# A change to a kernel

A Trainium2 kernel in raw Bass. Each change is traced through the code before it is run; then its result is given, and at the end why.

## The inputs

From the reference program:

~~~python
kernel_name = 'mk_prb_d1_jaxref_r4_eb16c9'
_drawn_inputs = setup_inputs
def setup_inputs(seed: int=0):
    np.random.seed(seed)
    _w = jnp.asarray
    def _L0_attn_setup():
        import jax, jax.numpy as jnp
        import numpy as np
        D_MODEL = 256
        STATE_DIM = 64
        BATCH = 4
        SEQ_LEN = 1024
        key = jax.random.key(seed)
        k_u, k_B, k_C = jax.random.split(key, 3)
        u = jax.random.normal(k_u, (BATCH, SEQ_LEN, D_MODEL), dtype=jnp.float32)
        log_lambda = jnp.linspace(2.94, 4.6, STATE_DIM, dtype=jnp.float32)
        B_w = jax.random.normal(k_B, (STATE_DIM, D_MODEL), dtype=jnp.float32) / np.sqrt(D_MODEL)
        C_w = jax.random.normal(k_C, (D_MODEL, STATE_DIM), dtype=jnp.float32) / np.sqrt(STATE_DIM)
        D = jnp.ones((D_MODEL,), dtype=jnp.float32)
        return {'u': u, 'log_lambda': log_lambda, 'B_w': B_w, 'C_w': C_w, 'D': D}
    _L0_attn_in = _L0_attn_setup()
    def _L0_ffn_setup():
        import jax, jax.numpy as jnp
        import numpy as np
        B, S, D, E, F = (4, 512, 256, 8, 1024)
        MIN_CAPACITY = 4
        def _make_waff():
            g = D // E
            scale = E / D
            w = np.zeros((E, D), np.float32)
            for i in range(E):
                w[i, i * g:(i + 1) * g] = scale
            return jnp.asarray(w)
        key = jax.random.key(seed)
        ks = jax.random.split(key, 6)
        inputs = jax.random.normal(ks[0], (B, S, D), dtype=jnp.float32)
        W1 = jax.random.normal(ks[1], (E, D, F), dtype=jnp.float32) * (1.0 / np.sqrt(D))
        b1 = jnp.zeros((E, F), dtype=jnp.float32)
        W2 = jax.random.normal(ks[2], (E, F, D), dtype=jnp.float32) * (1.0 / np.sqrt(F))
        b2 = jnp.zeros((E, D), dtype=jnp.float32)
        return {'inputs': inputs, 'waff': _make_waff(), 'W1': W1, 'b1': b1, 'W2': W2, 'b2': b2, 'affinity_threshold': jnp.float32(0.5)}
    _L0_ffn_in = _L0_ffn_setup()
    _d = {'L0_attn_u': _L0_attn_in['u'], 'L0_attn_log_lambda': _L0_attn_in['log_lambda'], 'L0_attn_B_w': _L0_attn_in['B_w'], 'L0_attn_C_w': _L0_attn_in['C_w'], 'L0_attn_D': _L0_attn_in['D'], 'L0_ffn_waff': _L0_ffn_in['waff'], 'L0_ffn_W1': _L0_ffn_in['W1'], 'L0_ffn_b1': _L0_ffn_in['b1'], 'L0_ffn_W2': _L0_ffn_in['W2'], 'L0_ffn_b2': _L0_ffn_in['b2'], 'L0_ffn_affinity_threshold': _L0_ffn_in['affinity_threshold']}
    _x0 = _d['L0_attn_u']
    _d['L0_attn_u'] = jax.random.normal(jax.random.fold_in(jax.random.key(seed), 1), (16, 512, 256), dtype=_x0.dtype)
    del _x0
    return _d
def setup_inputs(seed=0):
    import zlib
    import numpy as np
    out = dict(_drawn_inputs(seed))
    spreads = {'L0_attn_D': (1.0, 0.2), 'L0_ffn_b1': (0.0, 0.302), 'L0_ffn_b2': (0.0, 0.1)}
    factors = {}
    for name, (base, spread) in spreads.items():
        noise = np.random.default_rng([zlib.crc32(name.encode()), seed]).standard_normal(out[name].shape)
        drawn = base * np.exp(spread * noise) if base else spread * noise
        out[name] = jnp.asarray(drawn.astype(out[name].dtype))
    for name, factor in factors.items():
        out[name] = (out[name] * factor).astype(out[name].dtype)
    return out
~~~

## The kernel

This version passes the check below. Parts that the changes do not touch are left out, as marked.

~~~python
import concourse.bass as bass
from concourse import mybir
from contextlib import ExitStack
F32 = mybir.dt.float32
F16 = mybir.dt.float16
I32 = mybir.dt.int32
ACT = mybir.ActivationFunctionType
ALU = mybir.AluOpType
AX = mybir.AxisListType
P = 128
def moe_ssm_kernel(nc, u, log_lambda, B_w, C_w, D_w, waff, W1, b1, W2, b2, threshold, out, xn_dram, base_dram, num_dram):
    B, S, D = u.shape
    N = B_w.shape[0]
    E, _, F = W1.shape
    Q = S // P
    T = B * Q
    TE = T * E
    TOKENS = B * S
    K = D // P
    C = F // P
    W = 2 * P
    NT = TOKENS // W + E - 1
    NS = 2 * NT
    PAIRS = B // 2
    UW = K * F
    NE = N + E
    QD = Q * D
    assert N == 64 and B * E == P and K * F == C * D and PAIRS == E and NT % 2 == 1
    EPS = 1e-5
    XS = 2.0 ** 11
    NEAR = -(2.0 ** -25)
    UNITS = 2 * E
    LATE = 4
    EARLY = UNITS - LATE
    PEEL = 8
    u_v = u.rearrange("b (p q) d -> p b (q d)", q=Q)
    xn_v = xn_dram.rearrange("(b p q) d -> p b (q d)", p=P, q=Q)
    base_v = base_dram.rearrange("(b p q) d -> p b (q d)", p=P, q=Q)
# ... lines 39 to 45 stand in the diff
            return ctx.enter_context(nc.sbuf_tensor(name, [rows, cols], dt))
        def sem(name):
            return ctx.enter_context(nc.semaphore(name))
        def part(t, off, n):
            return t[:, off:off + n]
        area = sb("area", 4 * E * UW // 2)
        ring = sb("ring", 4 * UW)
        work = sb("work", 10 * QD)
        ident = sb("ident", P)
        ones = sb("ones", P)
        iota_f = sb("iota_f", NT + 1)
        iota16 = sb("iota16", P, F16)
        slot_val = sb("slot_val", B)
# ... lines 59 to 65 left out
        lam = sb("lam", 4)
# ... lines 67 to 70 left out
        exps = sb("exps", UNITS, I32)
# ... lines 72 to 75 left out
        wsum = sb("wsum", UNITS + 2)
        wmax = sb("wmax", UNITS)
        scale_w = sb("scale_w", UNITS)
# ... lines 79 to 90 left out
        search, cnt = small[:, 64:72], small[:, 72:80]
# ... lines 92 to 105 left out
        TG = T // 4
        PLANE = TG * NS // 2
        lo16 = part(area, (UNITS - 4) * UW, T * P // 2).bitcast(F16).rearrange("p (t l) -> p t l", l=P)
        plane_at = (UNITS - 2) * UW
        assert T * P // 2 <= 2 * UW and 3 * PLANE <= UW
        raw = [part(ring, n * UW, UW) for n in range(4)]
# ... lines 112 to 114 left out
        g_bc = part(work, 4 * QD, E * D)
        o = 4 * QD + E * D
        a_rows, eq_rows, key_hi, oh, aff, rden = [part(work, o + n * TE, TE) for n in range(6)]
        planes = [part(area, plane_at + n * PLANE, PLANE) for n in range(3)] + [part(work, o + 4 * TE, PLANE)]
        planes = [x.bitcast(F16).rearrange("p (t j) -> p t j", j=NS) for x in planes]
# ... lines 120 to 124 left out
        hi16, low16 = hi_f.bitcast(F16)[:, 0:T], lo_f.bitcast(F16)[:, 0:T]
# ... lines 126 to 130 left out
        scan_e, pos4, gap, pick = [part(work, n * TE, TE) for n in range(4)]
        pos_i, hi_i, lo_i = [part(work, 2 * TE + n * T, T).bitcast(I32) for n in range(3)]
        tcmp = part(work, 3 * TE, NT * E)
        key_i = part(work, 3 * TE, TE).bitcast(I32)
        stats = aff[:, 0:T * 6]
# ... lines 136 to 147 stand in the diff
        o = 3 * UW
        st_b = ring[0:N, o:o + D]
        st_c = ring[:, o + D:o + D + K * N].rearrange("p (k n) -> p k n", k=K)
        st_w = ring[0:E, o + 2 * D:o + 3 * D]
        st_b2 = ring[0:E, o + 3 * D:o + 4 * D]
        watsq = ring[:, o + 4 * D:o + 4 * D + K * E]
        iota_i = ring[:, o + 5 * D:o + 5 * D + P].bitcast(I32)
        st_b1 = ring[0:E * C, o + 6 * D:o + 6 * D + P]
# ... lines 156 to 170 left out
        ps_bu1 = psum("ps_bu1", S)
        ps_y = psum("ps_y", QD)
        ps_num = psum("ps_num", TE)
        ps_g = psum("ps_g", TE)
        ps_bu = [ps_bu0, ps_bu1]
        ps_h = [ps_t[:, 0:512], ps_t[:, 512:1024], ps_y[:, 0:512], ps_y[:, 512:1024]]
        CQ = C // 4
        QW = CQ * W
        ps_x = [ps_num, ps_g]
        ps_o = ps_bu
        s = {n: sem(n) for n in (
            "p_early", "p_late", "consts", "pe_const", "dve_const", "act_const", "lam_exp",
            "x_in0", "x_in1", "x_in2", "x_in3", "x_in4", "x_in5", "x_in6", "x_in7", "x_in8",
            "w_in0", "w_in1", "w_in2", "w_in3", "w_late",
# ... lines 185 to 194 stand in the diff
        def zero_out(i):
            return [ps_g[:, 0:2 * D], ps_t[:, S:S + 2 * D], ps_y[:, 0:2 * D], ps_y[:, 2 * D:4 * D]][i]
# ... lines 197 to 200 left out
        def wait(eng, sm, v):
            if not (isinstance(v, int) and v <= 0):
                eng.wait_ge(sm, v)
        def every_q(x, q):
# ... lines 205 to 210 stand in the diff
            eng.wait_ge(s["xt_ok"], K * (2 * i + 2))
        def home_free(eng, n):
            if n >= EARLY:
# ... lines 214 to 219 left out
        def _(sp):
            def u_in(i):
                sp.dma_start(xu_cols(i).rearrange("p (b c) -> p b c", b=2), u_v[:, 2 * i:2 * i + 2, :]).then_inc(s[f"x_in{i + 1}"], 16)
            def raw_in(n):
                e, w = unit(n)
                if n == 14:
                    sp.wait_ge(s["wsum_ok"], EARLY)
                    sp.wait_ge(s["wscale_ok"], EARLY)
                elif n == 15:
                    sp.wait_ge(base_out[7], 16)
                elif n >= 4:
                    sp.wait_ge(s["wlo_ok"], n - 3)
                    wait(sp, s["g_pe"], n - 4 - E + 1)
                if w == 0:
                    sp.dma_start(raw_at(n).rearrange("p (k f) -> p k f", k=K), w1_v[e]).then_inc(w_in[n % 4], 16)
                else:
                    sp.dma_start(raw_at(n).rearrange("p (c d) -> p c d", c=C), w2_v[e]).then_inc(w_in[n % 4], 16)
            def xn_store(i):
                sp.wait_ge(s["xn_ok"], 2 * i + 2)
                sp.dma_start(xn_v[:, 2 * i:2 * i + 2, :], xn_cols(i).rearrange("p (b c) -> p b c", b=2)).then_inc(xn_out[i], 16)
# ... lines 240 to 255 stand in the diff
            u_in(2)
            raw_in(0)
            u_in(3)
            raw_in(1)
            u_in(4)
            raw_in(2)
# ... lines 262 to 264 left out
            xn_store(0)
            sp.wait_ge(s["pe_const"], 2)
            sp.wait_ge(s["consts"], 2)
# ... lines 268 to 316 stand in the diff
                    sp.wait_ge(s["wlo_ok"], n)
                sp.dma_start(raw_late.rearrange("p (c d) -> p c d", c=C), w2_v[unit(n)[0]]).then_inc(s["w_late"], 16)
        @block.gpsimd
        def _(pool):
            g = nc.gpsimd
            link_n = [0]
            def link(ins):
                link_n[0] += 1
                ins.then_inc(s["r_pool"], 1)
                pool.wait_ge(s["r_pool"], link_n[0])
# ... lines 327 to 330 left out
            g.memset(ones[:], 1.0).then_inc(s["consts"], 1)
# ... lines 332 to 342 left out
            def gate(before):
                wait(pool, s["gates"], before)
                g.tensor_tensor(cnt[:, 5:6], ones[:, 0:1], ones[:, 0:1], ALU.add).then_inc(s["gates"], 1)
            pool.wait_ge(s["p_late"], 4 * 16)
            for b in range(B):
                pool.wait_ge(s["xn_ok"], b + 1)
                wait(pool, s["dx_ok"], 2 * b)
                g.tensor_tensor(dxn.rearrange("p (q d) -> p q d", q=Q), xn_(b).rearrange("p (q d) -> p q d", q=Q),
                                d_bc[:].rearrange("p (a d) -> p a d", a=1).to_broadcast([P, Q, D]),
# ... lines 352 to 362 stand in the diff
                g.tensor_tensor(c_bc[:, :], c_bc[:, :], g_bc[:, e * D:(e + 1) * D], ALU.add).then_inc(s["c_ok"], 1)
# ... lines 364 to 370 left out
            pool.wait_ge(s["idx_ok"], 1)
            bound = pool.to_reg(TOKENS - 1)
            def is_tile(j):
                return not isinstance(j, int) or 0 <= j < NT
            def step(m, r, gate_no):
                t_out, t_base = m - 5, m - 3
                if is_tile(m):
                    wait(pool, s["f_xt"], m - 1)
# ... lines 379 to 383 left out
                    for h in range(2):
                        g.indirect_dma_start(out=xg[r % 2][:, h * D:(h + 1) * D], out_offset=None, in_=xn_dram,
                                             in_offset=bass.IndirectOffsetOnAxis(
                                                 ap=idx_x[:, 2 * r + h:2 * r + h + 1], axis=0),
                                             bounds_check=bound, oob_is_err=False).then_inc(gx[r % 2], 16)
# ... lines 389 to 403 left out
                if is_tile(t_base):
# ... lines 405 to 407 left out
                    for h in range(2):
                        g.indirect_dma_start(out=bg[rb % 2][:, h * D:(h + 1) * D], out_offset=None, in_=base_dram,
                                             in_offset=bass.IndirectOffsetOnAxis(
                                                 ap=idx_b[:, 2 * rb + h:2 * rb + h + 1], axis=0),
                                             bounds_check=bound, oob_is_err=False).then_inc(gb[rb % 2], 16)
# ... lines 413 to 434 left out
        def _(act):
            a = nc.scalar
            act.dma_start(st_b, B_w).then_inc(s["p_early"], 16)
            act.dma_start(st_w, waff).then_inc(s["p_early"], 16)
            act.dma_start(st_c, C_w.rearrange("(k p) n -> p k n", p=P)).then_inc(s["p_early"], 16)
            act.dma_start(lam[0:N, 0:1], log_lambda).then_inc(s["p_early"], 16)
            act.dma_start(d_bc[:, :], D_w.partition_broadcast(P)).then_inc(s["p_late"], 16)
# ... lines 442 to 449 stand in the diff
                a.activation(rstd[:, cols], ve[:, cols], ACT.Sqrt).then_inc(s["std"], 1)
            def normal(b):
                act.wait_ge(s["rstd_ok"], b // 2 + 1)
                for q in range(Q):
                    t = b * Q + q
                    last = a.activation(xn_(b)[:, q * D:(q + 1) * D], xu_(b)[:, q * D:(q + 1) * D], ACT.Identity,
                                        scale=rstd[:, t:t + 1], bias=nmr[:, t:t + 1])
                last.then_inc(s["xn_ok"], 1)
            def turned(b):
                for k in range(K):
                    act.wait_ge(s["xt_ok"], K * b + k + 1)
                    wait(act, s["bu_ok"], b - 1)
                    a.copy(xnt[b % 2][:, k, :], ps_t[:, k * S:(k + 1) * S]).then_inc(s["xt_out"], 1)
            def weight_sum(n):
                act.wait_ge(w_in[n % 4], 16 * (n // 4 + 1))
                wait(act, s["wsum_ok"], n)
# ... lines 466 to 472 stand in the diff
                if i == 0:
                    act.wait_ge(s["g_pe"], E)
                    act.wait_ge(s["wsum_ok"], EARLY + 1)
                a.copy(g_bc[:, 2 * i * D:(2 * i + 2) * D], zero_out(i)).then_inc(s["g_out"], 1)
            deviation(0)
# ... lines 478 to 485 stand in the diff
                if b + 1 < B:
# ... lines 487 to 489 left out
                if b == 1:
                    act.wait_ge(s["b1_ok"], 1)
                    a.activation(small[:, 0:E], ps_g[:, 0:E], ACT.Sqrt).then_inc(s["act_const"], 1)
                    a.activation(gelu_b[:, :], b1t[:, :], ACT.Gelu).then_inc(s["gelu_ok"], 1)
# ... lines 494 to 510 stand in the diff
                chain[0] += 1
                ins.then_inc(s["search"], 1)
                act.wait_ge(s["search"], chain[0])
            def find(keys, digits, found, between):
                for n in range(digits):
                    then(a.activation(signs, keys, ACT.Sign, bias=bias, accum_out=total))
                    then(a.activation(above, total, ACT.Sign, bias=shift))
# ... lines 518 to 535 stand in the diff
                    act.wait_ge(s["f_h"], (j - 1) * 4)
                a.activation(xhi[p].rearrange("p k t -> p (k t)"), ps_x[p][:, 0:K * W], ACT.Copy,
                             scale=XS).then_inc(s["f_xhi"], 1)
            def hidden(j):
                e = act.value_load(tile_expert[0:1, bass.ds(j, 1)], min_val=0, max_val=E - 1)
                for qt in range(4):
# ... lines 542 to 544 left out
                    for c in range(qt * CQ, (qt + 1) * CQ):
# ... lines 546 to 561 stand in the diff
                for p in range(2):
                    step(i * 2 + p, p)
            hidden(NT - 1)
# ... lines 565 to 579 stand in the diff
                    wait(pe, s["xt_out"], K * (b - 1) + k + 1)
                    for q in range(Q):
# ... lines 582 to 587 stand in the diff
                for k in range(K):
                    last = t.matmul(ps_bu[b % 2][0:NE, :], bwk[:, k, :], xnt[b % 2][:, k, :], start=(k == 0), stop=(k == K - 1))
                last.then_inc(s["bu_ok"], 1)
            def routed(b):
                pe.wait_ge(s["scan_ok"], b + 1)
                for q in range(Q):
                    last = t.transpose(ps_num[:, q * P + b * E:q * P + (b + 1) * E], every_q(hs[b % 2][N:NE, :], q),
                                       ident[N:NE, N:NE])
                last.then_inc(s["num_ok"], 1)
            def states_out(b):
                pe.wait_ge(s["scan_ok"], b + 1)
                wait(pe, s["base_ok"], b)
                for q in range(Q):
# ... lines 601 to 622 stand in the diff
            pe.wait_ge(s["xt_out"], K * B)
            for q in range(Q):
                last = t.transpose(every_q(ps_t[:, 0:S], q), aff[:, q * P:(q + 1) * P], ident[:])
            last.then_inc(s["rows_t"], 1)
            pe.wait_ge(s["affsum_ok"], 1)
            t.matmul(ps_t[:, S:S + 1], ones[:], small[:, 16:17], start=True, stop=True).then_inc(s["aff_t"], 1)
# ... lines 629 to 632 left out
            t.matmul(ps_bu1[:, 0:E], ones16[:], rc16[:], start=True, stop=True).then_inc(s["counts_ok"], 1)
            states_out(B - 1)
            def zero_row(e):
                n = E + e
# ... lines 637 to 644 stand in the diff
                    pe.wait_ge(s["base_ok"], B)
                for c in range(C):
                    last = t.matmul(zero_out(e // 2)[:, e % 2 * D:(e % 2 + 1) * D],
                                    gelu_b[:, e * C + c:e * C + c + 1].to_broadcast([P, P]),
# ... lines 649 to 656 stand in the diff
                last.then_inc(s["plane_used"], 1)
# ... lines 658 to 667 left out
            def kept_rows():
                pe.wait_ge(s["kept_ok"], 1)
# ... lines 670 to 676 stand in the diff
                last.then_inc(s["kept_inv"], 1)
# ... lines 678 to 687 left out
            def up(j, p):
# ... lines 689 to 691 left out
                for qt in range(4):
                    if not (isinstance(j, int) and j < 1):
                        pe.wait_ge(s["f_gelu"], (j - 1) * 4 + (1 + qt))
                    for c in range(qt * CQ, (qt + 1) * CQ):
                        dst = ps_h[qt][:, c % CQ * W:(c % CQ + 1) * W]
# ... lines 697 to 703 left out
            def down(j, p):
# ... lines 705 to 708 left out
                if isinstance(j, int) and E - LATE <= j < E:
                    pe.wait_ge(s["wlo_ok"], E + j + 1)
# ... lines 711 to 714 left out
                for h in range(2):
                    for c in range(C):
# ... lines 717 to 720 left out
                        dst = ps_o[p][:, h * D:(h + 1) * D]
# ... lines 722 to 727 left out
            pe.wait_ge(s["idx_ok"], 1)
            pe.wait_ge(s["wlo_ok"], EARLY)
            pe.wait_ge(s["g_out"], 1)
            def step(j, p, k):
                rows_t(j + 1, 1 - p, k + p)
                if isinstance(j, int) and j == 0:
                    pe.wait_ge(s["rows_ok"], 1)
# ... lines 735 to 740 stand in the diff
                if not (isinstance(j, int) and j == 0):
# ... lines 742 to 752 left out
        def _(dve):
            v = nc.vector
            link_n = [0]
            def link(ins):
                link_n[0] += 1
                ins.then_inc(s["dve_chain"], 1)
                dve.wait_ge(s["dve_chain"], link_n[0])
# ... lines 760 to 764 left out
            def moments(b):
                dve.wait_ge(s[f"x_in{b}" if b < 2 else f"x_in{b // 2 + 1}"], 16)
                for q in range(Q):
                    c = (b * Q + q) * 6
                    last = v.bn_stats(stats[:, c:c + 6], xu_(b)[:, q * D:(q + 1) * D])
                return last
            def variance(i):
                c0, c1 = 2 * i * Q, (2 * i + 2) * Q
                for c in range(c0, c1):
                    last = v.bn_aggr(mv[:, 2 * c:2 * c + 2], stats[:, c * 6:(c + 1) * 6])
                link(last)
                v.tensor_scalar(ve[:, c0:c1], mv[:, 2 * c0:2 * c1].rearrange("p (t m) -> p t m", m=2)[:, :, 1],
                                EPS, None, ALU.add).then_inc(s["ve_ok"], 1)
            def rstd_of(i):
                c0, c1 = 2 * i * Q, (2 * i + 2) * Q
                r_, v_, n_ = rstd[:, c0:c1], ve[:, c0:c1], newt[:, c0:c1]
                dve.wait_ge(s["ve_ok"], i + 1)
                dve.wait_ge(s["std"], i + 1)
                link(v.reciprocal(r_, r_))
                link(v.scalar_tensor_tensor(out=n_, in0=r_, scalar=-0.5, in1=r_, op0=ALU.mult, op1=ALU.mult))
                link(v.tensor_tensor(n_, n_, v_, ALU.mult))
                link(v.scalar_tensor_tensor(out=r_, in0=n_, scalar=1.5, in1=r_, op0=ALU.add, op1=ALU.mult))
                v.scalar_tensor_tensor(out=nmr[:, c0:c1], in0=mv[:, 2 * c0:2 * c1].rearrange("p (t m) -> p t m", m=2)[:, :, 0],
                                       scalar=-1.0, in1=r_, op0=ALU.mult, op1=ALU.mult).then_inc(s["rstd_ok"], 1)
            def states(b):
                dve.wait_ge(s["bu_ok"], b + 1)
                wait(dve, s["y_ok"], b - 1)
                v.tensor_tensor_scan(hs[b % 2][0:NE, :], lam_c[0:NE, :].to_broadcast([NE, S]), ps_bu[b % 2][0:NE, :], 0.0,
                                     ALU.mult, ALU.add).then_inc(s["scan_ok"], 1)
            def add_y(b):
# ... lines 795 to 809 stand in the diff
                home_free(dve, n)
                v.scalar_tensor_tensor(out=low(e, w, 0, UW), in0=src, scalar=scale_w[:, n:n + 1], in1=high(e, w, 0, UW),
                                       op0=ALU.mult, op1=ALU.subtract).then_inc(s["wlo_ok"], 1)
            late_order = (14, 12, 13, 15)
            def largest(n):
                dve.wait_ge(w_in[n % 4], 16 * (n // 4 + 1))
                dve.wait_ge(s["wsum_ok"], EARLY + list(late_order).index(n))
                v.tensor_reduce(wsum[:, n:n + 1], raw_at(n), AX.X, ALU.max, apply_absolute_value=True).then_inc(s["wsum_ok"], 1)
# ... lines 818 to 821 left out
            def bt_(x):
                return x.rearrange("p (t a) -> p t a", a=1).to_broadcast([P, T, E])
            def be_(x):
                return x.rearrange("p (a e) -> p a e", a=1).to_broadcast([P, T, E])
# ... lines 826 to 844 stand in the diff
                v.tensor_copy(b1t[:, :], ps_g[:, 384:384 + E * C]).then_inc(s["b1_ok"], 1)
                dve.wait_ge(s["b1_ok"], 1)
                v.tensor_reduce(bmax[:, 0:E], b1t[:, :].rearrange("p (e c) -> p e c", c=C), AX.X, ALU.max,
                                apply_absolute_value=True).then_inc(s["bmax_ok"], 1)
            def w_norms():
                dve.wait_ge(s["act_const"], 1)
                link(v.tensor_scalar(small[:, 8:16], small[:, 0:8], 1e-30, None, ALU.max))
                link(v.reciprocal(small[:, 24:32], small[:, 8:16]))
                v.tensor_tensor(small[:, 32:40], small[:, 24:32], ps_g[:, 0:E], ALU.mult).then_inc(s["dve_const"], 1)
                dve.wait_ge(s["dve_const"], 2)
# ... lines 855 to 869 left out
            def denominators():
# ... lines 871 to 878 stand in the diff
                if b % 2 == 0 and b // 2 + 1 < PAIRS:
                    rstd_of(b // 2 + 1)
                if b + 4 < B:
                    last = moments(b + 4)
# ... lines 883 to 901 stand in the diff
                    norms()
# ... lines 903 to 911 left out
            link(v.tensor_reduce(best, te(pick), AX.X, ALU.max))
            link(v.tensor_tensor(et(oh), be_(small[:, 40:48]), bt_(best), ALU.is_equal))
            link(v.tensor_tensor_scan(scan_e, ones[:, 0:1].to_broadcast([P, TE]), oh, 0.0, ALU.mult, ALU.add))
# ... lines 915 to 921 stand in the diff
            dve.wait_ge(s["exp_ok"], 1)
# ... lines 923 to 939 left out
            v.tensor_copy(key_hi, key_i).then_inc(s["key_hi_ok"], 1)
            dve.wait_ge(s["key_hi_ok"], 1)
            link(v.tensor_scalar(key_i, eq_rows.bitcast(I32), 0xFFFF, None, ALU.bitwise_and))
            link(v.tensor_copy(eq_rows, key_i))
            low_half = eq_rows
# ... lines 945 to 968 left out
            def same(n):
                return iota16[:, 0:n].rearrange("p (a j) -> p a j", a=1).to_broadcast([P, TG, n])
            def places(g):
                def of(x, n):
                    return x[:, g * TG:(g + 1) * TG].rearrange("p (t a) -> p t a", a=1).to_broadcast([P, TG, n])
                if g == 0:
                    xn_free(dve, 7)
# ... lines 976 to 993 stand in the diff
            te_f = mask_slot[:, 0:NT]
            link(v.tensor_reduce(te_f, tc, AX.X, ALU.add))
# ... lines 996 to 1001 left out
            dve.wait_ge(s["plane_used"], 4)
# ... lines 1003 to 1010 left out
            v.tensor_copy(idx_all, iv).then_inc(s["idx_ok"], 1)
# ... lines 1012 to 1014 left out
            def kept():
                dve.wait_ge(s["lo_found"], 1)
# ... lines 1017 to 1031 left out
                v.tensor_tensor(eq_rows, eq_rows, gt, ALU.add).then_inc(s["kept_ok"], 1)
            def kept_places():
# ... lines 1034 to 1038 left out
                dve.wait_ge(s["plane_used"], 4)
# ... lines 1040 to 1044 left out
            def kept_mask():
                dve.wait_ge(s["kept_inv"], 1)
                dve.wait_ge(s["idx_ok"], 1)
                v.tensor_scalar(mask_slot, ps_bu1[:, 0:NS], 0.5, None, ALU.is_ge).then_inc(s["mask_ok"], 1)
            def tile_scales():
# ... lines 1050 to 1052 left out
                v.tensor_scalar(inv_in[:, :].bitcast(I32), tmp_i[:, 0:E], 23, None, ALU.logical_shift_left).then_inc(s["scales_ok"], 1)
                dve.wait_ge(s["scales_ok"], 1)
                link(v.scalar_tensor_tensor(out=small[:, 48:56], in0=inv_in[:, :], scalar=float(D) * 2.0 ** 15 * XS,
                                            in1=bmax[:, E:2 * E], op0=ALU.mult, op1=ALU.add))
                power_of_two(h_scale[:, :], small[:, 48:56], E, exp_h[:, :])
            def out_scales():
                dve.wait_ge(s["wscale_ok"], UNITS)
                ex_out = exps[:, E:2 * E]
                link(v.scalar_tensor_tensor(out=tmp_i[:, 0:E], in0=ex_out, scalar=-1.0, in1=exp_h[:, :],
                                            op0=ALU.mult, op1=ALU.subtract))
                link(v.tensor_scalar(tmp_i[:, 0:E], tmp_i[:, 0:E], 381.0, None, ALU.add))
                link(v.tensor_scalar(tmp_i[:, 0:E], tmp_i[:, 0:E], 1.0, 254.0, ALU.max, ALU.min))
                link(v.tensor_scalar(inv_out[:, :].bitcast(I32), tmp_i[:, 0:E], 23, None, ALU.logical_shift_left))
# ... lines 1066 to 1105 left out
            def step(j, p, k):
# ... lines 1107 to 1109 left out
                if first:
                    kept()
# ... lines 1112 to 1119 stand in the diff
                    dve.wait_ge(s["c_ok"], E)
                if isinstance(j, int) and 2 <= j < 2 + LATE:
                    low_part(EARLY + j - 2, raw_late)
# ... lines 1123 to 1159 left out
~~~

## The check

Each version is built for the chip and then run in the instruction-level simulator with its race detector on. The run must end, and the outputs must be finite and agree with the reference within bounds. A version can fail by a data race, a semaphore race, a deadlock, NaN or inf, wrong values, a read of memory that it has not written, or a refusal by the build. The simulator fills memory that was never written with NaN and refuses most reads of bytes that still belong to an earlier tile.

## Change 1, to the kernel above

~~~diff
--- before.py
+++ after.py
@@ -39,7 +39,6 @@
     out_rows = out.rearrange("b s d -> (b s) d")
     w1_v = W1.rearrange("e (k p) f -> e p k f", p=P)
     w2_v = W2.rearrange("e (c p) d -> e p c d", p=P)
-    bound_rows = num_dram.rearrange("r (n c) -> (r n) c", c=P)
     bmax_rows = num_dram.rearrange("(r m) c -> r (m c)", m=2)[8:9, :]
     with ExitStack() as ctx:
         def sb(name, cols, dt=F32, rows=P):
@@ -136,12 +135,6 @@
         mv, ve, nmr, newt = a_rows[:, 0:2 * T], a_rows[:, 2 * T:3 * T], a_rows[:, 3 * T:4 * T], a_rows[:, 4 * T:5 * T]
         junk = g_bc[:, 0:UW // 2].bitcast(F16)
         b1_all = g_bc[:, UW // 2:UW // 2 + E * P]
-        def wall(n):
-            if n < 6:
-                return part(eq_rows, n % 2 * P, P)
-            if n < EARLY:
-                return part(g_bc, UW // 2 + n % 2 * P, P)
-            return part(ring, 4 * UW - (n % 2 + 1) * P, P)
         raw_late = part(work, 4 * QD + E * D, UW)
         def raw_at(n):
             return {14: g_bc, 15: part(area, (UNITS - 1) * UW, UW)}.get(n, raw[n % 4])
@@ -185,10 +178,10 @@
             "ve_ok", "std", "rstd_ok", "xn_ok", "xt_ok", "xt_out", "bu_ok", "scan_ok", "num_ok", "y_ok", "dx_ok", "base_ok",
             "xn_out0", "xn_out1", "xn_out2", "xn_out3", "xn_out4", "xn_out5", "xn_out6", "xn_out7",
             "base_out0", "base_out1", "base_out2", "base_out3", "base_out4", "base_out5", "base_out6", "base_out7",
-            "wsum_ok", "bound_out", "bound_in", "wscale_ok", "whi_ok", "wlo_ok", "g_pe", "g_out", "c_ok", "b1_ok",
+            "wsum_ok", "bound_ok", "wscale_ok", "whi_ok", "wlo_ok", "g_pe", "g_out", "c_ok", "b1_ok",
             "dve_chain", "r_pool", "bmax_ok", "bmax_out", "bmax_in", "bmax_used", "scales_ok",
             "xnorm_ok", "xroot_ok", "gelu_ok", "aff_ok", "affsum_ok", "rows_t", "aff_t", "rows_ok", "oh_ok", "counts_ok", "exp_ok",
-            "search", "key_hi_ok", "hi_found", "key_lo_ok", "lo_found", "halves_ok", "rows_of_ok", "planes_ok", "plane_used", "idx_ok",
+            "search", "key_hi_ok", "hi_found", "key_lo_ok", "lo_found", "places_ok", "plane_used", "idx_ok",
             "kept_ok", "kept_t", "kept_read", "slots_ok", "kept_inv", "mask_ok",
             "gx0", "gx1", "gb0", "gb1", "sc0", "sc1", "ix", "ib", "gates", "cleared",
             "f_xt", "f_xhi", "f_xlo", "f_h", "f_gelu", "f_hhi", "f_hlo", "f_y", "f_yr", "f_ym", "f_o")}
@@ -205,6 +198,8 @@
             return x.rearrange("n (p q) -> n q p", q=Q)[:, q, :]
         def unit(n):
             return n % E, n // E
+        SUMS = (1, 2, 3, 4, 6, 7, 8, 9, 10, 11, 12, 14)
+        HIGHS = (3, 4, 5, 6, 7, 8, 9, 11, 12, 13, 14, 15)
         def xn_free(eng, i):
             eng.wait_ge(xn_out[i], 16)
             eng.wait_ge(s["dx_ok"], 2 * (2 * i + 2))
@@ -240,16 +235,6 @@
             def base_store(i):
                 sp.wait_ge(s["base_ok"], 2 * i + 2)
                 sp.dma_start(base_v[:, 2 * i:2 * i + 2, :], xu_cols(i).rearrange("p (b c) -> p b c", b=2)).then_inc(base_out[i], 16)
-            def bound(n):
-                sp.wait_ge(s["wsum_ok"], n + 1 if n < EARLY else UNITS)
-                sp.dma_start(bound_rows[n:n + 1, :].rearrange("a (p w) -> (a p) w", w=1), wsum[:, n:n + 1]).then_inc(s["bound_out"], 16)
-                sp.wait_ge(s["bound_out"], 16 * n + 16)
-                wait(sp, s["wscale_ok"], n - 1)
-                if n == 6:
-                    sp.wait_ge(s["bmax_used"], 1)
-                if n >= EARLY:
-                    sp.wait_ge(s["wlo_ok"], EARLY)
-                sp.dma_start(wall(n), bound_rows[n:n + 1, :].rearrange("a c -> (a c)").partition_broadcast(P)).then_inc(s["bound_in"], 16)
             for b in range(2):
                 sp.dma_start(xu_(b), u_v[:, b, :]).then_inc(s[f"x_in{b}"], 16)
             u_in(1)
@@ -268,49 +253,35 @@
             raw_in(3)
             sp.wait_ge(s["bmax_ok"], 1)
             sp.dma_start(bmax_rows.rearrange("a (p e) -> (a p) e", e=E), bmax[:, 0:E]).then_inc(s["bmax_out"], 16)
-            bound(0)
+            xn_store(1)
+            base_store(0)
             sp.wait_ge(s["bmax_out"], 16)
             sp.dma_start(b1_all, bmax_rows.rearrange("a c -> (a c)").partition_broadcast(P)).then_inc(s["bmax_in"], 16)
-            xn_store(1)
-            bound(1)
-            base_store(0)
-            bound(2)
             xn_store(2)
             raw_in(4)
-            bound(3)
+            base_store(1)
             raw_in(5)
-            base_store(1)
             xn_store(3)
             raw_in(6)
-            bound(4)
+            base_store(2)
             raw_in(7)
-            base_store(2)
-            bound(5)
             xn_store(4)
-            bound(6)
             raw_in(8)
             base_store(3)
-            bound(7)
+            raw_in(9)
             xn_store(5)
-            raw_in(9)
             raw_in(10)
             base_store(4)
-            bound(8)
+            xn_store(6)
             raw_in(11)
-            xn_store(6)
-            bound(9)
             base_store(5)
-            bound(10)
             xn_store(7)
-            bound(11)
             base_store(6)
             raw_in(12)
             raw_in(13)
             raw_in(14)
             base_store(7)
             raw_in(15)
-            for n in range(EARLY, UNITS):
-                bound(n)
             sp.wait_ge(s["mask_ok"], 1)
             for n in range(EARLY, UNITS):
                 if n > EARLY:
@@ -352,11 +323,6 @@
                                 ALU.mult).then_inc(s["dx_ok"], 1)
                 pool.wait_ge(s["dx_ok"], 2 * b + 1)
                 g.tensor_tensor(xu_(b), xu_(b), dxn, ALU.add).then_inc(s["dx_ok"], 1)
-            for i in range(4):
-                pool.wait_ge(s["halves_ok"], i + 1)
-                g.tensor_tensor(planes[i], planes[i],
-                                slot_val[:, :].rearrange("p (t a) -> p t a", a=1).to_broadcast([P, TG, NS]),
-                                ALU.mult).then_inc(s["planes_ok"], 1)
             def add_zero_row(e):
                 pool.wait_ge(s["g_out"], e // 2 + 1)
                 wait(pool, s["c_ok"], e)
@@ -442,8 +408,6 @@
             act.dma_start(st_b2, b2).then_inc(s["p_late"], 16)
             act.dma_start(st_b1, b1.rearrange("e (c p) -> (e c) p", p=P)).then_inc(s["p_late"], 16)
             act.dma_start(thr_bc[:, :], threshold.partition_broadcast(P)).then_inc(s["p_late"], 16)
-            act.wait_ge(s["p_early"], 4 * 16)
-            a.activation(lam[0:N, 1:2], lam[0:N, 0:1], ACT.Exp, scale=-1.0).then_inc(s["lam_exp"], 1)
             def deviation(i):
                 cols = slice(2 * i * Q, (2 * i + 2) * Q)
                 act.wait_ge(s["ve_ok"], i + 1)
@@ -466,7 +430,7 @@
                 a.activation(junk, raw_at(n), ACT.Abs, accum_out=wsum[:, n:n + 1]).then_inc(s["wsum_ok"], 1)
             def high_part(n, src):
                 e, w = unit(n)
-                act.wait_ge(s["wscale_ok"], n + 1)
+                act.wait_ge(s["wscale_ok"], min(n, EARLY) + 1)
                 home_free(act, n)
                 a.activation(high(e, w, 0, UW), src, ACT.Copy, scale=scale_w[:, n:n + 1]).then_inc(s["whi_ok"], 1)
             def zero_rows(i):
@@ -478,8 +442,8 @@
             normal(0)
             normal(1)
             turned(0)
-            sums = {1: [0], 2: [1], 3: [2], 4: [3], 6: [4], 7: [5], 8: [6], 9: [7], 11: [8], 12: [9], 13: [10], 14: [11]}
-            highs = {3: [0], 4: [1], 5: [2], 6: [3], 8: [4], 9: [5], 10: [6], 11: [7], 13: [8], 14: [9], 15: [10]}
+            act.wait_ge(s["p_early"], 4 * 16)
+            a.activation(lam[0:N, 1:2], lam[0:N, 0:1], ACT.Exp, scale=-1.0).then_inc(s["lam_exp"], 1)
             for b in range(B):
                 if b % 2 == 0 and b // 2 + 1 < PAIRS:
                     deviation(b // 2 + 1)
@@ -494,17 +458,16 @@
                 if b == 13:
                     act.wait_ge(s["xnorm_ok"], 1)
                     a.activation(sq0, xnorm, ACT.Sqrt).then_inc(s["xroot_ok"], 1)
-                for n in highs.get(b, []):
-                    high_part(n, raw_at(n))
-                for n in sums.get(b, []):
-                    weight_sum(n)
+                if b in HIGHS:
+                    high_part(HIGHS.index(b), raw_at(HIGHS.index(b)))
+                if b in SUMS:
+                    weight_sum(SUMS.index(b))
             act.wait_ge(s["aff_ok"], 1)
             a.activation(signs, aff, ACT.Copy, accum_out=small[:, 16:17]).then_inc(s["affsum_ok"], 1)
             act.wait_ge(s["rows_t"], 1)
             a.copy(a_rows, ps_t[:, 0:S]).then_inc(s["rows_ok"], 1)
             act.wait_ge(s["aff_t"], 1)
             a.activation(small[:, 20:21], ps_t[:, S:S + 1], ACT.Exp, scale=-1.0 / (TOKENS * E), bias=thr_bc[:, :]).then_inc(s["exp_ok"], 1)
-            high_part(11, raw[3])
             bias, total, above, shift = [search[:, n:n + 1] for n in range(4)]
             chain = [0]
             def then(ins):
@@ -518,18 +481,15 @@
                     last = a.activation(bias, above, ACT.Identity, scale=-(2.0 ** (digits - 2 - n)), bias=bias)
                     if n < digits - 1:
                         then(last)
-                        between(n)
+                        if between:
+                            between(n)
                 last.then_inc(found, 1)
-            def first_half(n):
-                pass
             def second_half(n):
-                if n == 7:
+                if n == 8:
                     for i in range(E // 2):
                         zero_rows(i)
-            act.wait_ge(s["key_hi_ok"], 1)
-            find(key_hi, 14, s["hi_found"], first_half)
-            act.wait_ge(s["key_lo_ok"], 1)
-            find(key_hi, 16, s["lo_found"], second_half)
+                if n == 10:
+                    split_x(0, 0)
             def split_x(j, p):
                 act.wait_ge(s["f_xt"], j + 1)
                 if not (isinstance(j, int) and j < 2):
@@ -546,16 +506,18 @@
                         ins = a.activation(h32[:, c * W:(c + 1) * W], ps_h[qt][:, c % CQ * W:(c % CQ + 1) * W], ACT.Gelu,
                                            bias=b1t[:, bass.ds(e * C + c, 1)], scale=inv_in[:, bass.ds(e, 1)])
                     ins.then_inc(s["f_gelu"], 1)
-            act.wait_ge(s["idx_ok"], 1)
-            act.wait_ge(s["scales_ok"], 1)
             def step(j, p):
                 split_x(j + 1, 1 - p)
                 hidden(j)
                 if isinstance(j, int) and 2 <= j < 2 + LATE:
                     act.wait_ge(s["w_late"], 16 * (j - 1))
                     high_part(EARLY + j - 2, raw_late)
-            split_x(0, 0)
+            act.wait_ge(s["key_hi_ok"], 1)
+            find(key_hi, 14, s["hi_found"], None)
+            act.wait_ge(s["key_lo_ok"], 1)
+            find(key_hi, 16, s["lo_found"], second_half)
             act.wait_ge(s["wsum_ok"], UNITS)
+            act.wait_ge(s["scales_ok"], 1)
             for j in range(PEEL):
                 step(j, j % 2)
             with act.Fori(PEEL // 2, NT // 2) as i:
@@ -565,15 +527,7 @@
         @block.tensor
         def _(pe):
             t = nc.tensor
-            pe.wait_ge(s["p_early"], 4 * 16)
             pe.wait_ge(s["consts"], 1)
-            for k in range(K):
-                t.transpose(ps_bu1[:, k * N:(k + 1) * N], st_b[:, k * P:(k + 1) * P], ident[0:N, 0:N])
-            for k in range(K):
-                t.transpose(ps_bu1[0:N, 128 + k * P:128 + (k + 1) * P], st_c[:, k, :], ident[:])
-            for k in range(K):
-                last = t.transpose(ps_bu1[:, 384 + k * E:384 + (k + 1) * E], st_w[:, k * P:(k + 1) * P], ident[0:E, 0:E])
-            last.then_inc(s["pe_const"], 1)
             def turn(b):
                 pe.wait_ge(s["xn_ok"], b + 1)
                 for k in range(K):
@@ -582,6 +536,15 @@
                         last = t.transpose(every_q(ps_t[:, k * S:(k + 1) * S], q),
                                            xn_(b)[:, q * D + k * P:q * D + (k + 1) * P], ident[:])
                     last.then_inc(s["xt_ok"], 1)
+            turn(0)
+            pe.wait_ge(s["p_early"], 4 * 16)
+            for k in range(K):
+                t.transpose(ps_bu1[:, k * N:(k + 1) * N], st_b[:, k * P:(k + 1) * P], ident[0:N, 0:N])
+            for k in range(K):
+                t.transpose(ps_bu1[0:N, 128 + k * P:128 + (k + 1) * P], st_c[:, k, :], ident[:])
+            for k in range(K):
+                last = t.transpose(ps_bu1[:, 384 + k * E:384 + (k + 1) * E], st_w[:, k * P:(k + 1) * P], ident[0:E, 0:E])
+            last.then_inc(s["pe_const"], 1)
             def states_in(b):
                 pe.wait_ge(s["xt_out"], K * (b + 1))
                 wait(pe, s["scan_ok"], b - 1)
@@ -601,22 +564,32 @@
                     last = t.matmul(ps_y[:, q * D:(q + 1) * D], every_q(hs[b % 2][0:N, :], q), ct[0:N, :],
                                     start=True, stop=True)
                 last.then_inc(s["y_ok"], 1)
-            turn(0)
-            pe.wait_ge(s["p_late"], 4 * 16)
+            def constants():
+                pe.wait_ge(s["p_late"], 4 * 16)
+                t.matmul(ps_g[:, 128:128 + D], ones[0:E, :], st_b2, start=True, stop=True)
+                t.transpose(ps_g[:, 384:384 + E * C], st_b1, ident[0:E * C, 0:E * C])
+                for k in range(K):
+                    last = t.matmul(ps_g[:, 0:E], ones[:], watsq[:, k * E:(k + 1) * E], start=(k == 0), stop=(k == K - 1))
+                last.then_inc(s["pe_const"], 1)
+            def bound(n, dst):
+                return t.matmul(dst, wsum[:, n:n + 1].to_broadcast([P, P]), ident[:], start=True, stop=True)
             pe.wait_ge(s["dve_const"], 1)
-            t.matmul(ps_g[:, 128:128 + D], ones[0:E, :], st_b2, start=True, stop=True)
-            t.transpose(ps_g[:, 384:384 + E * C], st_b1, ident[0:E * C, 0:E * C])
-            for k in range(K):
-                last = t.matmul(ps_g[:, 0:E], ones[:], watsq[:, k * E:(k + 1) * E], start=(k == 0), stop=(k == K - 1))
-            last.then_inc(s["pe_const"], 1)
             for b in range(B):
                 if b + 1 < B:
                     turn(b + 1)
                 states_in(b)
+                if b == 0:
+                    constants()
                 if b > 0:
                     routed(b - 1)
                     if b < B - 1:
                         states_out(b - 1)
+                if b - 1 in SUMS:
+                    n = SUMS.index(b - 1)
+                    pe.wait_ge(s["wsum_ok"], n + 1)
+                    pe.wait_ge(s["dve_const"], 2)
+                    wait(pe, s["wscale_ok"], n)
+                    bound(n, ps_g[:, 0:P]).then_inc(s["bound_ok"], 1)
             routed(B - 1)
             states_out(B - 2)
             pe.wait_ge(s["aff_ok"], 1)
@@ -637,8 +610,7 @@
                 pe.wait_ge(w_in[n % 4], 16 * (n // 4 + 1))
                 if e == 0:
                     pe.wait_ge(s["gelu_ok"], 1)
-                    pe.wait_ge(s["act_const"], 1)
-                    pe.wait_ge(s["dve_const"], 2)
+                    pe.wait_ge(s["wscale_ok"], EARLY)
                 if e == 2:
                     pe.wait_ge(s["exp_ok"], 1)
                 if e == 4:
@@ -649,8 +621,7 @@
                                     raw_at(n)[:, c * D:(c + 1) * D], start=(c == 0), stop=(c == C - 1))
                 last.then_inc(s["g_pe"], 1)
             def tokens_of(g):
-                pe.wait_ge(s["rows_of_ok"], g + 1)
-                pe.wait_ge(s["planes_ok"], g + 1)
+                pe.wait_ge(s["places_ok"], g + 1)
                 for i in range(TG):
                     last = t.matmul(ps_num[:, g * NS:(g + 1) * NS], lo16[:, g * TG + i, :], planes[g][:, i, :],
                                     start=(i == 0), stop=(i == TG - 1))
@@ -670,7 +641,13 @@
                 for q in range(Q):
                     last = t.transpose(ps_bu0[:, q * P:(q + 1) * P], every_q(eq_rows, q), ident[:])
                 last.then_inc(s["kept_t"], 1)
+            def late_bounds():
+                pe.wait_ge(s["wsum_ok"], UNITS)
+                for n in range(EARLY, UNITS):
+                    last = bound(n, ps_bu1[:, (n - EARLY) * P:(n - EARLY + 1) * P])
+                last.then_inc(s["bound_ok"], 1)
             def kept_slots():
+                pe.wait_ge(s["wscale_ok"], EARLY + 1)
                 pe.wait_ge(s["slots_ok"], 1)
                 for i in range(T):
                     last = t.matmul(ps_bu1[:, 0:NS], lo16[:, i, :], planes[i // TG][:, i % TG, :], start=(i == 0), stop=(i == T - 1))
@@ -735,6 +712,7 @@
                     pe.wait_ge(s["g_out"], PAIRS // 2)
                 up(j, p)
                 if isinstance(j, int) and j == 0:
+                    late_bounds()
                     kept_rows()
                 if isinstance(j, int) and j == 1:
                     kept_slots()
@@ -795,15 +773,20 @@
                 dve.wait_ge(s["y_ok"], b + 1)
                 dve.wait_ge(s["dx_ok"], 2 * b + 2)
                 v.tensor_tensor(xu_(b), ps_y[:, :], xu_(b), ALU.add).then_inc(s["base_ok"], 1)
-            def weight_scales(n):
-                dve.wait_ge(s["bound_in"], 16 * n + 16)
-                m, ex = wmax[:, n:n + 1], exps[:, n:n + 1]
-                link(v.tensor_reduce(m, wall(n), AX.X, ALU.max))
+            def scale_from(n, count, sums):
+                m, ex = wmax[:, n:n + count], exps[:, n:n + count]
+                link(v.tensor_reduce(m, sums.rearrange("p (n c) -> p n c", c=P), AX.X, ALU.max))
                 link(v.tensor_scalar(ex, m.bitcast(I32), 23, None, ALU.logical_shift_right))
                 link(v.tensor_scalar(ex, ex, -1.0, 268.0, ALU.mult, ALU.add))
                 link(v.tensor_scalar(ex, ex, 250.0, 4.0, ALU.min, ALU.max))
-                v.tensor_scalar(scale_w[:, n:n + 1].bitcast(I32), ex, 23, None,
+                v.tensor_scalar(scale_w[:, n:n + count].bitcast(I32), ex, 23, None,
                                 ALU.logical_shift_left).then_inc(s["wscale_ok"], 1)
+            def weight_scales(n):
+                dve.wait_ge(s["bound_ok"], n + 1)
+                scale_from(n, 1, ps_g[:, 0:P])
+            def late_scales():
+                dve.wait_ge(s["bound_ok"], EARLY + 1)
+                scale_from(EARLY, LATE, ps_bu1[:, 0:LATE * P])
             def low_part(n, src):
                 e, w = unit(n)
                 dve.wait_ge(s["whi_ok"], n + 1)
@@ -826,19 +809,19 @@
             moments(0)
             link(moments(1))
             variance(0)
+            rstd_of(0)
+            moments(2)
+            link(moments(3))
+            variance(1)
             dve.wait_ge(s["pe_const"], 1)
             v.tensor_copy(bwk[:, :, 0:N], ps_bu1[:, 0:K * N].rearrange("p (k n) -> p k n", k=K))
             v.tensor_copy(ct[0:N, :], ps_bu1[0:N, 128:128 + D])
             link(v.tensor_copy(bwk[:, :, N:NE], ps_bu1[:, 384:384 + K * E].rearrange("p (k n) -> p k n", k=K)))
             v.tensor_tensor(watsq.rearrange("p (k n) -> p k n", k=K), bwk[:, :, N:NE], bwk[:, :, N:NE], ALU.mult).then_inc(s["dve_const"], 1)
-            rstd_of(0)
             dve.wait_ge(s["lam_exp"], 1)
             dve.wait_ge(s["consts"], 1)
             link(v.tensor_scalar(lam[0:N, 2:3], lam[0:N, 1:2], 1.0, None, ALU.add))
             link(v.reciprocal(lam[0:N, 3:4], lam[0:N, 2:3]))
-            moments(2)
-            link(moments(3))
-            variance(1)
             def setup():
                 dve.wait_ge(s["pe_const"], 2)
                 v.tensor_copy(c_bc[:, :], ps_g[:, 128:128 + D])
@@ -871,8 +854,6 @@
                 link(v.tensor_tensor(te(den), bt_(xnorm), be_(wnorm[:, :]), ALU.mult))
                 link(v.tensor_scalar(den, den, 1e-9, None, ALU.add))
                 link(v.reciprocal(rden, den))
-            lows = {4: [0], 5: [1], 6: [2], 7: [3], 9: [4], 10: [5], 11: [6], 12: [7], 14: [8], 15: [9]}
-            scales = {3: [0], 4: [1], 5: [2], 6: [3], 8: [4], 9: [5], 10: [6], 11: [7], 13: [8], 14: [9], 15: [10]}
             for b in range(B):
                 if b > 1:
                     add_y(b - 2)
@@ -883,19 +864,19 @@
                     if b % 2 == 1:
                         link(last)
                         variance((b + 3) // 2)
-                for n in scales.get(b, []):
-                    weight_scales(n)
                 if b == 13:
                     link(v.memset(cnt[:, 0:1], 0.0))
                     square_norms()
                 states(b)
-                for n in lows.get(b, []):
-                    low_part(n, raw_at(n))
+                if b - 1 in SUMS:
+                    weight_scales(SUMS.index(b - 1))
+                if b - 1 in HIGHS and HIGHS.index(b - 1) < 10:
+                    low_part(HIGHS.index(b - 1), raw_at(HIGHS.index(b - 1)))
                 if b == 0:
                     setup()
-                if b == 3:
+                if b == 1:
                     w_norms()
-                if b == 4:
+                if b == 8:
                     dve.wait_ge(s["bmax_in"], 16)
                     v.tensor_reduce(bmax[:, E:2 * E], b1_all.rearrange("a (p e) -> a e p", e=E), AX.X, ALU.max).then_inc(s["bmax_used"], 1)
                 if b == 14:
@@ -915,7 +896,6 @@
             so_far = scan_e.rearrange("p (e t) -> p e t", e=E)[:, :, T - 1]
             v.tensor_copy(rc16[:], so_far).then_inc(s["oh_ok"], 1)
             add_y(B - 2)
-            weight_scales(11)
             dve.wait_ge(s["rows_ok"], 1)
             cap = small[:, 21:22]
             link(v.tensor_scalar(eq_rows, a_rows, 0.0, 0.0, ALU.is_ge, ALU.add, accum_out=cnt[:, 2:3]))
@@ -976,18 +956,23 @@
                 if g == 3:
                     dve.wait_ge(s["rows_t"], 1)
                     dve.wait_ge(s["affsum_ok"], 1)
-                v.tensor_tensor(planes[g], same(NS), of(hi16, NS), ALU.is_equal).then_inc(s["halves_ok"], 1)
+                link(v.tensor_tensor(planes[g], same(NS), of(hi16, NS), ALU.is_equal))
                 if g == 0:
                     xn_free(dve, 6)
                     dve.wait_ge(base_out[6], 16)
-                v.tensor_tensor(lo16[:, g * TG:(g + 1) * TG, :], same(P), of(low16, P), ALU.is_equal).then_inc(s["rows_of_ok"], 1)
+                v.tensor_tensor(lo16[:, g * TG:(g + 1) * TG, :], same(P), of(low16, P), ALU.is_equal)
+                v.tensor_tensor(planes[g], planes[g], slot_val[:, :].rearrange("p (t a) -> p t a", a=1).to_broadcast([P, TG, NS]),
+                                ALU.mult).then_inc(s["places_ok"], 1)
+            def second_digits():
+                dve.wait_ge(s["hi_found"], 1)
+                v.tensor_scalar(search[:, 4:5], search[:, 0:1], -1.0, None, ALU.mult)
+                link(v.tensor_scalar(key_hi, key_hi, search[:, 0:1], 2.0 ** 17, ALU.add, ALU.mult))
+                v.memset(search[:, 0:1], -(2.0 ** 15 - 0.5))
+                v.tensor_tensor(key_hi, key_hi, low_half, ALU.add).then_inc(s["key_lo_ok"], 1)
             for g in range(4):
                 places(g)
-            dve.wait_ge(s["hi_found"], 1)
-            v.tensor_scalar(search[:, 4:5], search[:, 0:1], -1.0, None, ALU.mult)
-            link(v.tensor_scalar(key_hi, key_hi, search[:, 0:1], 2.0 ** 17, ALU.add, ALU.mult))
-            v.memset(search[:, 0:1], -(2.0 ** 15 - 0.5))
-            v.tensor_tensor(key_hi, key_hi, low_half, ALU.add).then_inc(s["key_lo_ok"], 1)
+                if g == 2:
+                    second_digits()
             tc = tcmp.rearrange("p (j e) -> p j e", e=E)
             link(v.tensor_tensor(tc, iota_f[:, 0:NT].rearrange("p (j a) -> p j a", a=1).to_broadcast([P, NT, E]),
                                  t_incl.rearrange("p (a e) -> p a e", a=1).to_broadcast([P, NT, E]), ALU.is_ge))
@@ -1112,8 +1097,7 @@
                 h_parts(j, p)
                 if first:
                     kept_places()
-                    for n in range(EARLY, UNITS):
-                        weight_scales(n)
+                    late_scales()
                 if second:
                     kept_mask()
                     out_scales()
~~~

### Trace

1. Hunks in order.
- `bound_rows` and `wall` go.
- `bound_out`, `bound_in`, `halves_ok`, `rows_of_ok` and `planes_ok` become `bound_ok` and `places_ok`. `SUMS` and `HIGHS` are added.
- SP loses `bound(n)` and its stores are reordered.
- Pool loses the `slot_val` multiply of `planes`.
- ACT: `lam_exp` moves after `turned(0)`; `high_part` waits `min(n, EARLY) + 1`; `high_part(11)` enters the batch loop; zero rows move to digit 8 and `split_x(0, 0)` to digit 10 of the second find.
- PE: `turn(0)` comes first, `constants()` sits inside batch 0, `bound` matmuls write `ps_g[:, 0:P]`, `late_bounds` writes `ps_bu1[:, 0:512]`, `tokens_of` waits `places_ok`, and `kept_slots` waits `wscale_ok` 13.
- DVE: `scale_from`, `late_scales`, setup order, in-place plane multiply, `second_digits` after g == 2, and one `late_scales()` in place of four `weight_scales(n)`.

2. Sizes. B=16, Q=4, T=64, E=8, TE=512, UW=2048, UNITS=16, LATE=4, EARLY=12, NT=32+7=39, NS=78. `ps_g` is one 2 KiB bank, and so is `ps_bu1` (S=512).

3. Is `bound` legal and right? `matmul(dst, wsum[:, n:n+1].to_broadcast([P, P]), ident[:])` gives out[i,j] = wsum[j], since each column j of the identity picks partition j. Both operands are fp32 in SBUF. The output is 128 columns, or 4 × 128 = 512 for the late ones, one bank in all. `tensor_reduce` over `(n c)` with c=P then yields the per-unit maximum. The values are right.

4. Does `bound(0)` collide in `ps_g`? Columns 0:8 hold the norms, 128:384 the bias and 384: b1. DVE reads the latter two in `setup` at b=0, ACT takes the Sqrt at b=1 after `b1_ok`, and DVE's last read increments `dve_const` to 2. PE waits `dve_const` 2 before the matmul at b=2. Later trips wait `wscale_ok` n, after DVE's reduce of the previous one. The bank is handed over cleanly. `zero_row(0)` overwrites the whole bank after `wscale_ok` 12, which covers `act_const` and `dve_const` too.

5. Can the batch loops lock each other? First trip: ACT b=1 does `weight_sum(0)`, PE b=2 `bound(0)`, DVE b=2 the scale, ACT b=3 `high_part(0)`, DVE b=4 `low_part(0)`, which releases `raw_in(4)` (needed by ACT b=6).
Middle trip n=4: the sum is at ACT 6, the bound at PE 7, the scale at DVE 7 after `states(7)`, the high part at ACT 7, the low part at DVE 8. DVE 7 needs nothing from the end of ACT 7.
Last trip n=11: sum at ACT 14, bound and scale at 15, high part at ACT 15. `raw_in(11)` waits `wlo_ok` 8, from n=7: high part at ACT 11, low part at DVE 12, before ACT 14. `base_store(5)` needs `base_ok` 12, `add_y(11)` at DVE 13. No cycle shows; the body of `home_free` for early units is left out.

6. Setup order. PE `turn(0)` needs `xn_ok` 1, which DVE now provides before waiting on `pe_const`. ACT reaches the lambda Exp after `turned(0)`, and DVE waits `lam_exp` only after `dve_const` 1. `constants()` reads `watsq` after PE's `dve_const` 1 wait. SP's `raw_in(3)` over the staging area still waits `pe_const` 2. That part flows.

7. Planes. The compare is linked, so `planes[g]` is complete before the in-place multiply. The `lo16` compare stands between, and the multiply increments `places_ok`; the DVE queue is strict FIFO. `slot_val` was read by Pool alone and is now read by DVE. Its writer is in left-out Pool lines, before the `dx_ok` increments that DVE already waits in `add_y`. Whether that writer is linked is not printed, so a small doubt stays.

8. `second_digits` at g == 2 waits `hi_found`. The first find has no `between`, and it needs only `key_hi_ok`, which DVE has already given. `places(3)` writes 624 words from `aff` on, leaving `key_hi` and `eq_rows` alone. At digit 10, ACT waits `f_xt` 1; DVE reaches `idx_ok` without `lo_found`, which it waits only in `kept()`, inside its first step. The zero rows at digit 8 come before it. Nothing printed closes a loop here.

9. Late scales. PE step 0 does `up`, `late_bounds` (`bound_ok` to 13), then `kept_rows`. DVE in its first step does `kept`, `h_parts`, `kept_places`, then `late_scales`, waiting for 13. PE `kept_slots` in step 1 waits `wscale_ok` EARLY+1 = 13 before it overwrites `ps_bu1`, so that bank is ordered.

10. How many increments does `wscale_ok` get now? `scale_from` ends in a single `.then_inc(s["wscale_ok"], 1)` whatever `count` is. There are 12 calls through `weight_scales(0..11)` and one through `late_scales` with count 4. The total is 13, where the older text gave 12 + 4 = 16.
Which waits use it? `high_part` is adapted: `min(n, EARLY) + 1` gives at most 13. `raw_in(14)` and `zero_row` wait 12, and `kept_slots` waits 13. The remaining one is in `out_scales`: `dve.wait_ge(s["wscale_ok"], UNITS)`, that is 16. No hunk touches it, since the last DVE hunks change only `places`, the loop around it, and the call in `first`.

11. Is `out_scales` reached? The last hunk's context keeps `if second: kept_mask(); out_scales()`. So DVE in its second step finishes `kept_mask` and then waits for 16 with the semaphore at 13. The only printed incrementer is DVE's own `scale_from`, already past. Old counting needed exactly 16 = UNITS, so no hidden helper is required to explain the passing version. DVE stops there. PE, ACT and Pool then run out of `f_hlo`, `f_o` and similar increments and stop as well.

12. Weighing. The wait for 16 against 13 increments fails on every schedule, in the second tile. The only earlier doubt is the order of `slot_val` between Pool and DVE, possible but unsupported by a printed line. The forecast is a hang, with DVE standing at `out_scales`.

Verdict before the run: it deadlocks (chance of passing: 3 in 100).

### Result

The version deadlocked.

~~~text
DeadlockException: Deadlock detected!
simulate(): machine quiescent with 9 timeline(s) still parked — deadlock:
  The program has branches, so an instruction said to be still to come may never run.
  Core 0: DVE is stuck at I-8377 (TensorScalarPtr, kernel.py:1046): wscale_ok (Sem151) is 13 and must be >= 16. Everything found on this core that adds to it has run; DVE I-8341 (TensorScalarPtr, kernel.py:782) is the last in program order.
  Core 0: SP is stuck at I-133 (DMACopy, kernel.py:289): wlo_ok (Sem153) is 12 and must be >= 13. DVE I-8450 (TensorScalarPtr, kernel.py:794) would add 1, but comes 30 instructions after I-8377, where DVE is stuck; 3 more instructions would add to it.
  Core 0: PE is stuck at I-3959 (EventSemaphore, just before kernel.py:677): f_xlo (Sem202) is 3 and must be >= 4. DVE I-8417 (TensorScalarPtr, kernel.py:1055) would add 1, but comes 15 instructions after I-8377, where DVE is stuck; 7 more instructions would add to it.
  Core 0: ACT is stuck at I-1442 (EventSemaphore, just before kernel.py:506): f_h (Sem203) is 12 and must be >= 13. PE I-4019 (Matmult, kernel.py:679) would add 1, but comes 20 instructions after I-3959, where PE is stuck; 31 more instructions would add to it.
  Core 0: PL is stuck at I-358 (EventSemaphore, just before kernel.py:316): f_o (Sem210) is 0 and must be >= 1. DVE I-8415 (TensorTensor, kernel.py:1088) would ad
~~~

## Trying a fix

Steps 10 and 11 found this fault: DVE stands at the `wscale_ok` wait in `out_scales`, 13 against 16, because `late_scales` adds one increment for four units. A repair must lower that wait to the new total, `EARLY + 1`; the stops of SP, PE, ACT and PL follow from it.

~~~diff
--- before.py
+++ after.py
@@ -1042,5 +1042,5 @@
                 power_of_two(h_scale[:, :], small[:, 48:56], E, exp_h[:, :])
             def out_scales():
-                dve.wait_ge(s["wscale_ok"], UNITS)
+                dve.wait_ge(s["wscale_ok"], EARLY + 1)
                 ex_out = exps[:, E:2 * E]
                 link(v.scalar_tensor_tensor(out=tmp_i[:, 0:E], in0=ex_out, scalar=-1.0, in1=exp_h[:, :],
~~~

`scale_from` increments `wscale_ok` only at its last instruction, so 13 means that all sixteen scales and exponents are written, and `out_scales` still waits for them all. The other printed waits on it ask for at most 13. The risk is a second fault that the stop hid, in the later tiles, such as a race between the early `split_x(0, 0)` and DVE or PE, or in left-out lines. Nothing printed shows one. Chance of passing: 85 in 100.

The patched version passed the check.

The run confirms that 13 is the total `out_scales` can wait for, and that the pass needed nothing else; the patched version was not run on a chip. The patch cures the fault and gives up nothing of the change. "A repair must lower that wait" is too strong: four one-unit `scale_from` calls would also reach 16, at the price of the batching and of raising the wait in `kept_slots` to `UNITS`.

## Why change 1 failed

The deciding rule comes from the code and the message: a wait must not ask for more than the increments that can arrive. Before change 1, each of the four late units called `weight_scales(n)`, so the count reached `UNITS`. A chip would hang too. The Trainium skill's "Debugging Trainium Hangs" names unsatisfiable semaphore waits as a cause; a chip was not run.

The trace in hindsight. The forecast was right. Steps 10 and 11 decided it, and their count and the place of the stop hold.

One detail of step 11 is false: "run out of `f_hlo`, `f_o` and similar increments". PE is stuck on `f_xlo` and ACT on `f_h`; of the two named, the message shows `f_o` alone, for Pool. The step also leaves out SP, which is stuck on `wlo_ok`.

Two details that did not decide the forecast are false as well. Step 4 says that `zero_row(0)` overwrites the whole bank, but its destination is `zero_out(e // 2)[:, e % 2 * D:(e % 2 + 1) * D]`, which is columns 0 to 255; `zero_row(1)` writes the other half. Step 6 says that DVE provides `xn_ok`, but ACT increments it in `normal`, after DVE's `rstd_ok`.

Step 10 is incomplete where it calls the wait in `out_scales` "The remaining one". PE's batch loop also has `wait(pe, s["wscale_ok"], n)`, which step 4 had named; with n at most 11, the increments satisfy it.

Steps 5, 7 and 8 rested partly on left-out lines (`home_free`, the writer of `slot_val`, other waits on the way to `idx_ok`). The pass of the patched version settles the `slot_val` doubt and the suspected loops for the simulator only.

To carry over. When a change merges several per-item calls into one batched call that increments a semaphore once, recount the total and check every wait on that semaphore against it, above all waits in functions that the diff does not touch.
